# Expert up-projection pipeline: a spare PSUM bank for the last tile of chunk 0, reordered chunk 1, and one row turn per place

A Trainium2 kernel in raw Bass, reviewed for correctness before it was run.

## The reference

~~~python
import numpy as np
import jax
import jax.numpy as jnp
def _softmax(x, axis=-1):
    return jax.nn.softmax(x, axis=axis)
def _gelu(x):
    return jax.nn.gelu(x, approximate=True)
def _silu(x):
    return jax.nn.silu(x)
def _sigmoid(x):
    return jax.nn.sigmoid(x)
def _layernorm(x, axis=-1, eps=1e-05):
    m = jnp.mean(x, axis=axis, keepdims=True)
    v = jnp.var(x, axis=axis, keepdims=True)
    return (x - m) / jnp.sqrt(v + eps)
def _scatter_add(tgt, idx, src, axis=0):
    return tgt.at[idx].add(src)
def _segment_sum(src, seg, n):
    return jax.ops.segment_sum(src, seg, n)
kernel_name = 'mk_prb_d1_jaxref_r4_4d53b1'
def setup_inputs(seed: int=0):
    np.random.seed(seed)
    _w = jnp.asarray
    def _L0_attn_setup():
        import jax, jax.numpy as jnp
        import numpy as np
        DECAY_CONSTANT = 1.0
        def _build_decay_matrices(weight, decay_value, S, dtype):
            i = jnp.arange(S)[:, None]
            j = jnp.arange(S)[None, :]
            mask = j >= i
            e = jnp.where(mask, (j - i).astype(dtype), jnp.asarray(0.0, dtype))
            dv0 = jnp.clip(decay_value[0, 0], 0.9, 1.0).astype(dtype)
            dv1 = jnp.clip(decay_value[1, 0], 0.9, 1.0).astype(dtype)
            w0 = weight[0].astype(dtype)
            w1 = weight[1].astype(dtype)
            Wr = jnp.where(mask, w0[:, None] * (dv0 ** e / DECAY_CONSTANT), jnp.asarray(0.0, dtype))
            Wc = jnp.where(mask, w1[None, :] * dv1 ** (e / DECAY_CONSTANT), jnp.asarray(0.0, dtype))
            return (Wr, Wc)
        key = jax.random.key(seed)
        kx, kw = jax.random.split(key)
        B, E, S = (4, 512, 512)
        x = jax.random.normal(kx, (B, E, S), dtype=jnp.float32)
        weight = jax.random.normal(kw, (2, S), dtype=jnp.float32)
        bias = jnp.zeros((S,), dtype=jnp.float32)
        decay_value = jnp.ones((2, 1), dtype=jnp.float32)
        return {'x': x, 'weight': weight, 'bias': bias, 'decay_value': decay_value}
    _L0_attn_in = _L0_attn_setup()
    def _L0_ffn_setup():
        import jax, jax.numpy as jnp
        import numpy as np
        E = 8
        TOP_K = 2
        D = 512
        M = 1792
        B, S = (2, 512)
        key = jax.random.key(seed)
        kx, kg, k1, k2, k3 = jax.random.split(key, 5)
        x = jax.random.normal(kx, (B, S, D), dtype=jnp.float32)
        gate_w = jax.random.normal(kg, (D, E), dtype=jnp.float32) / np.sqrt(D)
        w1 = jax.random.normal(k1, (E, D, M), dtype=jnp.float32) / np.sqrt(D)
        w2 = jax.random.normal(k2, (E, M, D), dtype=jnp.float32) / np.sqrt(M)
        w3 = jax.random.normal(k3, (E, D, M), dtype=jnp.float32) / np.sqrt(D)
        return {'x': x, 'gate_w': gate_w, 'w1': w1, 'w2': w2, 'w3': w3}
    _L0_ffn_in = _L0_ffn_setup()
    _d = {'L0_attn_x': _L0_attn_in['x'], 'L0_attn_weight': _L0_attn_in['weight'], 'L0_attn_bias': _L0_attn_in['bias'], 'L0_attn_decay_value': _L0_attn_in['decay_value'], 'L0_ffn_gate_w': _L0_ffn_in['gate_w'], 'L0_ffn_w1': _L0_ffn_in['w1'], 'L0_ffn_w2': _L0_ffn_in['w2'], 'L0_ffn_w3': _L0_ffn_in['w3']}
    _x0 = _d['L0_attn_x']
    _d['L0_attn_x'] = jax.random.normal(jax.random.fold_in(jax.random.key(seed), 1), (2, 1024, 512), dtype=_x0.dtype)
    del _x0
    return _d
def reference(L0_attn_x, L0_attn_weight, L0_attn_bias, L0_attn_decay_value, L0_ffn_gate_w, L0_ffn_w1, L0_ffn_w2, L0_ffn_w3):
    def _L0_attn_ref(x, weight, bias, decay_value):
        import jax, jax.numpy as jnp
        import numpy as np
        DECAY_CONSTANT = 1.0
        def _build_decay_matrices(weight, decay_value, S, dtype):
            i = jnp.arange(S)[:, None]
            j = jnp.arange(S)[None, :]
            mask = j >= i
            e = jnp.where(mask, (j - i).astype(dtype), jnp.asarray(0.0, dtype))
            dv0 = jnp.clip(decay_value[0, 0], 0.9, 1.0).astype(dtype)
            dv1 = jnp.clip(decay_value[1, 0], 0.9, 1.0).astype(dtype)
            w0 = weight[0].astype(dtype)
            w1 = weight[1].astype(dtype)
            Wr = jnp.where(mask, w0[:, None] * (dv0 ** e / DECAY_CONSTANT), jnp.asarray(0.0, dtype))
            Wc = jnp.where(mask, w1[None, :] * dv1 ** (e / DECAY_CONSTANT), jnp.asarray(0.0, dtype))
            return (Wr, Wc)
        B, E, S = x.shape
        Wr, Wc = _build_decay_matrices(weight, decay_value, S, x.dtype)
        out = jnp.einsum('bes,st->bet', x, Wr + Wc)
        out = out + bias.astype(x.dtype)
        return out
    def _L0_ffn_ref(x, gate_w, w1, w2, w3):
        import jax, jax.numpy as jnp
        import numpy as np
        E = 8
        TOP_K = 2
        D = 512
        M = 1792
        B, S = (2, 512)
        b, s, d = x.shape
        x_flat = x.reshape(-1, d)
        router_logits = x_flat @ gate_w
        router_probs = jax.nn.softmax(router_logits, axis=-1)
        topk_w, topk_idx = jax.lax.top_k(router_probs, TOP_K)
        topk_w = topk_w / jnp.sum(topk_w, axis=-1, keepdims=True)
        idx_flat = topk_idx.reshape(-1)
        sort_idx = jnp.argsort(idx_flat)
        x_rep_sort = jnp.take(x_flat, sort_idx // TOP_K, axis=0)
        group_sizes = jnp.bincount(idx_flat, length=E).astype(jnp.int32)
        h = jax.lax.ragged_dot(x_rep_sort, w1, group_sizes)
        h = jax.nn.silu(h) * jax.lax.ragged_dot(x_rep_sort, w3, group_sizes)
        out_sort = jax.lax.ragged_dot(h, w2, group_sizes)
        inv_sort_idx = jnp.argsort(sort_idx)
        out_rep = jnp.take(out_sort, inv_sort_idx, axis=0).reshape(-1, TOP_K, d)
        out = jnp.einsum('tkd,tk->td', out_rep, topk_w)
        return out.reshape(b, s, d)
    x = L0_attn_x
    xn = _layernorm(x, axis=-1)
    x = x + _L0_attn_ref(xn, L0_attn_weight, L0_attn_bias, L0_attn_decay_value) + _L0_ffn_ref(xn, L0_ffn_gate_w, L0_ffn_w1, L0_ffn_w2, L0_ffn_w3)
    return x
_drawn_inputs = setup_inputs
def setup_inputs(seed=0):
    import zlib
    import numpy as np
    out = dict(_drawn_inputs(seed))
    spreads = {'L0_attn_bias': (0.0, 0.289), 'L0_attn_decay_value': (1.0, 0.2)}
    factors = {}
    for name, (base, spread) in spreads.items():
        noise = np.random.default_rng([zlib.crc32(name.encode()), seed]).standard_normal(out[name].shape)
        drawn = base * np.exp(spread * noise) if base else spread * noise
        out[name] = jnp.asarray(drawn.astype(out[name].dtype))
    for name, factor in factors.items():
        out[name] = (out[name] * factor).astype(out[name].dtype)
    return out
~~~

## The kernel before

This version passed the check below.

Parts that the change does not touch are left out, as marked.

~~~python
from contextlib import ExitStack
import concourse.bass as bass
from concourse import mybir
F32 = mybir.dt.float32
F32R = mybir.dt.float32r
I32 = mybir.dt.int32
U32 = mybir.dt.uint32
ALU = mybir.AluOpType
ACT = mybir.ActivationFunctionType
AX_X = mybir.AxisListType.X
ds = bass.ds
P = 128
TOP_K = 2
EPS = 1e-5
TPS = 5
RAW_BUF = [0, 1, 2, 0, 1, 2, 1]
W13_BUF = [0, 1, 2, 0, 1, 2, 3]
W2_BUF = [0, 1, 2, 0, 1, 2, 3]
def reuse_distance(bufs):
    n = len(bufs)
    return [next(d for d in range(1, n + 1) if bufs[(c - d) % n] == bufs[c]) for c in range(n)]
def decay_moe_kernel(nc, x, weight, bias, decay_value, gate_w, w1, w2, w3, out):
    B, S, D = x.shape
    T = B * S
    E, _, M = w1.shape
    NT = T // P
    DC = D // P
    MC = M // len(RAW_BUF)
    NCH = M // MC
    MP = MC // P
    SLOTS = TPS * P
    NS = (TOP_K * T + E * (SLOTS - 1)) // SLOTS
    NST = NS + 1
    NTAB = NST * TPS
    G = 4
    NG = NT // G
    NKT = TOP_K * NT
    PICK = 8
    MAX_SB = -(-T // SLOTS)
    W13 = DC * 2 * MC
    W2E = MP * D
    RAW_DIST, W2_DIST = map(reuse_distance, (RAW_BUF, W2_BUF))
    def w2_used(k):
        q, r = divmod(k, NCH)
        return q * (NCH - 1) + r + 1 if r < NCH - 1 else (q + 1) * (NCH - 1) + 1
    RAW_CREDIT = 1 + max(RAW_DIST[n % NCH] - n - 1 for n in range(2, NCH + 2))
    USED_CREDIT = 1 + max(-w2_used(n - W2_DIST[n % NCH]) for n in range(1, NCH + 1))
    DECAY_CREDIT = 2
    XN_CREDIT = 16
    BASE_CREDIT = 4
    G_CREDIT = 2
    GT_CREDIT = 1
    Y_CREDIT = 1
# ... lines 54 to 56 left out
    xn_dram = nc.dram_tensor("xn_rows", (T + P, D), F32).ap()
    xn_tiles = xn_dram[0:T, :].rearrange("(t p) d -> t p d", p=P)
    ctx = ExitStack()
    with ctx:
        ctx.enter_context(nc.allow_non_contiguous_dma(reason="small vectors"))
        at = [nc.sbuf_base + (-nc.sbuf_base) % 64]
        def place(name, shape, dt, offset=None):
# ... lines 64 to 66 left out
            if offset is None:
                offset = at[0]
                at[0] += size + (-size) % 64
            return nc.alloc_sbuf_tensor_at(name, shape, dt, offset=offset)
        raw_at, raw = [], []
        for b in range(3):
# ... lines 73 to 96 left out
        o = x_at
        silu, g, gT_hi, gT_lo, y = [], [], [], [], []
        for j in range(2):
            silu.append(place(f"silu{j}", [P, MC], F32, o)); o += 4 * MC
        for j in range(TPS):
            g.append(place(f"g{j}", [P, MC], F32, o)); o += 4 * MC
        for j in range(TPS):
            gT_hi.append(place(f"gT_hi{j}", [P, MP, P], F32R, o)); o += 4 * MC
            gT_lo.append(place(f"gT_lo{j}", [P, MP, P], F32R, o)); o += 4 * MC
        assert o <= x_at + 4 * (NT - G) * D
        o = x_at + 4 * (NT - TPS) * D
# ... lines 108 to 117 left out
        xn = [place(f"xn{q}", [P, D], F32, xg_at + 4 * D * q) for q in range(G)]
        assert G <= TPS and NKT * 2 * NTAB <= TPS * 2 * D
        xnT = place("xnT", [P, NT, DC, P], F32, w13_at[2])
        assert NT * D <= 4 * W13
# ... lines 122 to 135 left out
        w0_col = place("w0_col", [P, DC], F32)
        gate = place("gate", [P, DC, E], F32)
        stats = place("stats", [P, NT, 6], F32)
        mv = place("mv", [P, NT, 2], F32)
# ... lines 140 to 144 left out
        R = [place(f"route{n}", [P, NT, E], F32) for n in range(8)]
        V = [place(f"route_v{n}", [P, NT], F32) for n in range(8)]
        C = [place(f"count{n}", [P, E], F32) for n in range(8)]
        Q = [place(f"sb_tab{n}", [P, NST, E], F32) for n in range(3)]
# ... lines 149 to 163 left out
        def psum(name):
            return ctx.enter_context(nc.psum_tensor(name, [P, D], F32))
        ab = [psum(f"ab{b}") for b in range(2)]
        gT_ps = psum("gT_ps")
        out_ps = [psum(f"out_ps{j}") for j in range(TPS)]
        decay_ps = [gT_ps, out_ps[TPS - 1]]
        logitsT_ps = [out_ps[1], out_ps[2]]
        logits = out_ps[0][:, 0:NT * E]
# ... lines 172 to 174 left out
        def sem(name):
            return ctx.enter_context(nc.semaphore(name))
# ... lines 177 to 187 left out
        xn_ready = sem("xn_ready")
        xn_stored = [sem(f"xn_stored{q}") for q in range(G)]
        xnT_full = sem("xnT_full")
        xnT_ready = sem("xnT_ready")
        logitsT_full = sem("logitsT_full")
        logitsT_ready = sem("logitsT_ready")
        logits_full = sem("logits_full")
        decay_full = sem("decay_full")
        decay_out_ready = sem("decay_out_ready")
        bias_added = sem("bias_added")
        base_ready = sem("base_ready")
        base_stored = sem("base_stored")
        last_base_stored = sem("last_base_stored")
        spare_stored = sem("spare_stored")
        shifted_ready = sem("shifted_ready")
        exp_ready = sem("exp_ready")
        chosen_ready = sem("chosen_ready")
        prefix_full = sem("prefix_full")
        tab_ready = sem("tab_ready")
        pick_ready = sem("pick_ready")
        table_full = sem("table_full")
        ids_ready = sem("ids_ready")
        raw_loaded = [sem(f"raw_loaded{b}") for b in range(3)]
        hi13_done = sem("hi13_done")
        hi2_done = sem("hi2_done")
        lo13_done = sem("lo13_done")
        lo2_done = sem("lo2_done")
        chunk_used = sem("chunk_used")
        ids_copied = sem("ids_copied")
        gathered = [sem(f"gathered{j}") for j in range(TPS)]
        xT_full = sem("xT_full")
        xT_hi_done = sem("xT_hi_done")
        xT_ready = sem("xT_ready")
        ab_full = sem("ab_full")
        silu_ready = sem("silu_ready")
        g_ready = sem("g_ready")
        gT_full = sem("gT_full")
        gT_hi_done = sem("gT_hi_done")
        gT_ready = sem("gT_ready")
        out_full = sem("out_full")
        y_ready = sem("y_ready")
        y_added = sem("y_added")
        TURN_AT = [(0, 1)] + [(n,) for n in range(2, TPS)] + [()]
        NT_ROW, EXPERT_ROW = 0, 1
        def tiles_of(eng, s):
            return eng.value_load(tab[0:1, NT_ROW, ds(s, 1)], min_val=0, max_val=TPS)
        def expert_of(eng, s):
            return eng.value_load(tab[0:1, EXPERT_ROW, ds(s, 1)], min_val=0, max_val=E - 1)
        def for_tiles(eng, nt, body, between=None):
            for j in reversed(range(TPS)):
                if j:
                    with eng.If(nt > j):
                        body(j)
                else:
                    body(j)
                if between:
                    between(TPS - 1 - j)
        def bc(ap, shape):
            return ap.to_broadcast(shape)
        block = ctx.enter_context(nc.Block())
        @block.sync
        def _(sp):
            sp.dma_start(dv[:, :], decay_value.rearrange("k a -> a k").to_broadcast([P, 2])).then_inc(dv_loaded, 16)
            sp.dma_start(w1_row[:, :], weight[1:2, :].to_broadcast([P, D])).then_inc(w1_loaded, 16)
            for n in range(NG):
                sp.dma_start(xs[:, n * G:(n + 1) * G, :], x_tiles[n]).then_inc(x_loaded[n], 16)
                if n == 0:
                    sp.dma_start(w0_col[:, :], weight[0, :].rearrange("(k p) -> p k", p=P)).then_inc(w0_loaded, 16)
                    sp.dma_start(gate[:, :, :], gate_w.rearrange("(k p) e -> p k e", p=P)).then_inc(gate_loaded, 16)
                    sp.dma_start(bias_row[:, :], bias.rearrange("(a d) -> a d", a=1).to_broadcast([P, D]))\
                        .then_inc(bias_loaded, 16)
            with sp.Fori(0, NG) as i:
                for q in range(G):
                    sp.wait_ge(xn_ready, i * G + q + 1)
                    sp.dma_start(xn_tiles[ds(i * G + q, 1)].rearrange("a p d -> (a p) d"),
                                 xn[q][:, :]).then_inc(xn_stored[q], 16)
            sp.wait_ge(tab_ready, 1)
            def load_chunk(expert, c, buf):
                w13_dst = raw[buf][:, 0:W13].rearrange("p (k h m) -> p k h m", k=DC, h=2)
                for h, w in enumerate((w1, w3)):
                    src = w[ds(expert, 1), :, c * MC:(c + 1) * MC].rearrange("a (k p) m -> (a p) k m", p=P)
                    sp.dma_start(w13_dst[:, :, h, :], src).then_inc(raw_loaded[buf], 16)
                src = w2[ds(expert, 1), c * MC:(c + 1) * MC, :].rearrange("a (k p) d -> (a p) k d", p=P)
                sp.dma_start(raw[buf][:, W13:W13 + W2E].rearrange("p (k d) -> p k d", k=MP), src)\
                    .then_inc(raw_loaded[buf], 16)
            expert = expert_of(sp, 0)
            for n in range(2):
                load_chunk(expert, n, RAW_BUF[n])
            sp.wait_ge(base_ready, NT + BASE_CREDIT)
            with sp.Fori(0, NS) as s:
                with sp.If(tiles_of(sp, s) > 0):
                    expert = expert_of(sp, s)
                    for n in range(2, NCH + 2):
                        c = n % NCH
                        sp.wait_ge(lo13_done, s * NCH + (n + 1 - RAW_DIST[c] + RAW_CREDIT))
                        sp.wait_ge(lo2_done, s * NCH + (n + 1 - RAW_DIST[c] + RAW_CREDIT))
                        if n == NCH:
                            expert = expert_of(sp, s + 1)
                        load_chunk(expert, c, RAW_BUF[c])
        @block.gpsimd
        def _(pool):
# ... lines 289 to 336 left out
            def gather(s):
                pool.tensor_copy(gather_ids[:, :], ids[:, ds(s * TPS, TPS)]).then_inc(ids_copied, 1)
                pool.reg_add(copies, copies, 1)
                for j in reversed(range(TPS)):
                    pool.wait_ge(spare_stored, 32)
# ... lines 342 to 356 left out
            with pool.Fori(0, NS) as s:
                nt = tiles_of(pool, s)
                with pool.If(nt > 0):
                    for n in range(1, NCH + 1):
# ... lines 361 to 364 left out
                        if n == 1:
                            with pool.If(s > 0):
                                pool.wait_ge(y_added, added)
                            pool.tensor_copy(scatter_ids[:, :], ids[:, ds(s * TPS, TPS)]).then_inc(ids_copied, 1)
                            pool.reg_add(copies, copies, 1)
                            pool.wait_ge(ids_copied, copies)
                    def add(j):
                        pool.reg_add(computed, computed, 1)
                        pool.reg_add(added, added, 16)
                        pool.wait_ge(spare_stored, 32)
                        pool.wait_ge(y_ready, computed)
# ... lines 376 to 380 left out
        def _(act):
            act.wait_ge(consts_ready, 12)
            def turned_out(t, q):
                act.wait_ge(xnT_full, t + 1)
                act.activation(xnT[:, ds(t, 1), :, :].rearrange("p a k t -> p (a k t)"), ab[q % 2][:, :], ACT.Copy)\
                    .then_inc(xnT_ready, 1)
            def root(n):
# ... lines 388 to 392 left out
            for n in range(NG):
                for q in range(G):
                    turned_out(n * G + q, q)
                if n + 1 < NG:
                    root(n + 1)
                else:
                    act.wait_ge(base_ready, 1)
                    act.activation(scrap[:, 6:7], scrap[:, 5:6], ACT.Exp)
                act.wait_ge(logitsT_full, n + 1)
                act.activation(logitsT[0:E, n * G * P:(n + 1) * G * P], logitsT_ps[n % 2][0:E, :], ACT.Copy)\
                    .then_inc(logitsT_ready, 1)
            act.wait_ge(shifted_ready, 1)
            act.activation(R[1][:, :, :], R[0][:, :, :], ACT.Exp).then_inc(exp_ready, 1)
            act.wait_ge(y_ready, Y_CREDIT)
            act.activation(scrap[:, 4:5], scrap[:, 3:4], ACT.Silu)
            def decayed_out(i, q):
                act.wait_ge(decay_full, i * G + q + 1)
                act.wait_ge(base_ready, i * G + (q + 1 - G + BASE_CREDIT))
                act.activation(decay_out[q][:, :], decay_ps[q % 2][:, :], ACT.Copy).then_inc(decay_out_ready, 1)
            with act.Fori(0, NG - 1) as i:
                for q in range(G):
                    decayed_out(i, q)
            def hi13(s, n, h):
                c = n % NCH
                b = RAW_BUF[c]
                loads = sum(RAW_BUF[m % NCH] == b for m in range(n + 1))
                act.wait_ge(raw_loaded[b], s * (48 * RAW_BUF.count(b)) + 48 * loads)
                part = slice(h * W13 // 2, (h + 1) * W13 // 2)
                act.activation(w13_hi[W13_BUF[c]][:, part], raw[b][:, part], ACT.Copy).then_inc(hi13_done, 1)
            def hi2(s, n):
                c = n % NCH
                if n:
                    act.wait_ge(chunk_used, s * (NCH - 1) + (w2_used(n - W2_DIST[c]) + USED_CREDIT))
                act.activation(w2_hi[W2_BUF[c]][:, :], raw[RAW_BUF[c]][:, W13:W13 + W2E], ACT.Copy)\
                    .then_inc(hi2_done, 1)
            def turn_hi(s, n):
                j = TPS - 1 - n
                act.wait_ge(xT_full, s * TPS + (n + 1))
                act.activation(xT_hi[j][:, :, :].rearrange("p k t -> p (k t)"), ab[j % 2][:, :], ACT.Copy)\
                    .then_inc(xT_hi_done, 1)
            for h in range(2):
                hi13(0, 0, h)
            hi2(0, 0)
            act.wait_ge(table_full, 1)
            for h in range(2):
                hi13(0, 1, h)
            for q in range(G):
                decayed_out(NG - 1, q)
            for n in range(TPS):
                turn_hi(0, n)
            act.wait_ge(base_stored, 16 * (NG - 1))
            units = act.alloc_register("act_units")
            turned = act.alloc_register("act_turned")
            tiles = act.alloc_register("act_tiles")
            for r in (units, turned, tiles):
                act.reg_mov(r, 0)
            with act.Fori(0, NS) as s:
                nt = tiles_of(act, s)
                with act.If(nt > 0):
                    for step in range(NCH + 1):
                        def unit(j):
                            if step > 0:
                                act.reg_add(turned, turned, 1)
                                act.wait_ge(gT_full, turned)
                                act.activation(gT_hi[j][:, :, :].rearrange("p k t -> p (k t)"),
                                               gT_ps[:, 0:MC], ACT.Copy).then_inc(gT_hi_done, 1)
                            if step < NCH:
                                act.reg_add(units, units, 1)
                                act.wait_ge(ab_full, units)
                                act.activation(silu[j % 2][:, :], ab[j % 2][:, 0:MC], ACT.Silu)\
                                    .then_inc(silu_ready, 1)
                        def split(place):
                            if step == NCH:
                                for n in TURN_AT[place]:
                                    turn_hi(s + 1, n)
                            elif place == TPS - 1:
                                for h in range(2):
                                    hi13(s, step + 2, h)
                                hi2(s, step + 1)
                        for_tiles(act, nt, unit, split)
                    def result(j):
                        act.reg_add(tiles, tiles, 1)
                        act.wait_ge(out_full, tiles)
                        act.wait_ge(last_base_stored, 16)
                        act.wait_ge(ids_copied, s * 2 + 2)
                        act.activation(y[j][:, :], out_ps[j][:, :], ACT.Copy,
                                       scale=slot_w[:, ds(s * TPS + j, 1)]).then_inc(y_ready, 1)
                    for_tiles(act, nt, result)
        @block.vector
        def _(dve):
            steps = [0]
            def step_of(ins):
                steps[0] += 1
                ins.then_inc(dve_step, 1)
                return steps[0]
            def chain(ins):
                dve.wait_ge(dve_step, step_of(ins))
            dve.memset(scrap[:, 8:9], 0.0).then_inc(decay_out_ready, DECAY_CREDIT)
            dve.memset(scrap[:, 9:10], 0.0).then_inc(lo13_done, RAW_CREDIT)
            dve.memset(scrap[:, 10:11], 0.0).then_inc(g_ready, G_CREDIT)
            dve.memset(scrap[:, 11:12], 0.0).then_inc(gT_ready, GT_CREDIT)
            for q in range(G):
                dve.memset(scrap[:, 12 + q:13 + q], 0.0).then_inc(xn_stored[q], XN_CREDIT)
            dve.wait_ge(dv_loaded, 16)
            chain(dve.tensor_scalar(dv[:, :], dv[:, :], 0.9, 1.0, ALU.max, ALU.min))
            dve.wait_ge(consts_ready, 12)
            for k in range(2):
                last = dve.tensor_tensor_scan(power[k][:, :], bc(dv[:, k:k + 1], [P, D]), diagonal[:, :], 0.0,
                                              ALU.mult, ALU.add)
            chain(last)
            dve.wait_ge(w1_loaded, 16)
            for k in range(DC):
                n = D - k * P
                last = dve.tensor_tensor(decay[:, k, 0:n], power[1][:, 0:n], w1_row[:, k * P:D], ALU.mult)
            chain(last)
            def variances(n):
                dve.wait_ge(x_loaded[n], 16)
                tiles = range(n * G, (n + 1) * G)
                done = [step_of(dve.bn_stats(stats[:, t, :], xs[:, t, :])) for t in tiles]
                for t, count in zip(tiles, done):
                    dve.wait_ge(dve_step, count)
                    last = dve.bn_aggr(mv[:, t, :], stats[:, t, :])
                last.then_inc(var_ready, 1)
            def normalize(n):
                part = slice(n * G, (n + 1) * G)
                dve.wait_ge(var_ready, n + 1)
                dve.wait_ge(sd_ready, n + 1)
                chain(dve.reciprocal(rs[:, part], sd[:, part]))
                chain(dve.scalar_tensor_tensor(nt1[:, part], mv[:, part, 1], EPS, rs[:, part], ALU.add, ALU.mult))
                chain(dve.scalar_tensor_tensor(nt1[:, part], nt1[:, part], -0.5, rs[:, part], ALU.mult, ALU.mult))
                chain(dve.scalar_tensor_tensor(rstd[:, part], nt1[:, part], 1.5, rs[:, part], ALU.add, ALU.mult))
                for q in range(G):
                    t = n * G + q
# ... lines 526 to 541 left out
            def over_e(v):
                return bc(v[:, :].unsqueeze(2), te)
            def by_e(v):
                return bc(v[:, :].unsqueeze(1), te)
            dve.wait_ge(logits_full, NG)
            lg = logits.rearrange("p (t e) -> p t e", e=E)
# ... lines 548 to 589 left out
            while k < E:
                dve.tensor_copy(b[:, 0:k], a[:, 0:k])
                chain(dve.tensor_tensor(b[:, k:E], a[:, k:E], a[:, 0:E - k], ALU.add))
                a, b, k = b, spare_c.pop() if spare_c else None, 2 * k
            sb_end = a
            first_sb = C[6]
# ... lines 596 to 615 left out
            for k, hot in enumerate((4, 6)):
                last = step_of(dve.tensor_tensor(R[3 + 2 * k][:, :, :], R[hot][:, :, :], rank[:, :, :], ALU.mult))
            dve.wait_ge(dve_step, last)
            for k in range(TOP_K):
                last = step_of(dve.tensor_reduce(slot_f[:, k, :], R[3 + 2 * k][:, :, :], AX_X, ALU.add))
            dve.wait_ge(dve_step, last)
            chain(dve.tensor_copy(slot_i[:, :, :], slot_f[:, :, :]))
            lanes = P - 1
# ... lines 624 to 628 left out
            for k in range(TOP_K):
                for t in range(0, NT, PICK):
                    part, kt = slice(t, t + PICK), slice(k * NT + t, k * NT + t + PICK)
                    lane_shape, tile_shape = [P, PICK, P], [P, PICK, NTAB]
                    def along(v):
                        return bc(v.unsqueeze(2), tile_shape)
                    chain(dve.tensor_tensor(pick_tile[:, kt, 0, :], bc(lane_iota[:, 0:NTAB].unsqueeze(1), tile_shape),
                                            along(tile_f[:, k, part]), ALU.is_equal))
                    chain(dve.tensor_tensor(pick_tile[:, kt, 1, :], pick_tile[:, kt, 0, :],
                                            along(top_w[:, k, part]), ALU.mult))
                    dve.tensor_tensor(pick_tile[:, kt, 0, :], pick_tile[:, kt, 0, :],
                                      along(token1[:, part]), ALU.mult)
                    dve.tensor_tensor(pick_lane[:, kt, :], bc(lane_iota[:, :].unsqueeze(1), lane_shape),
                                      bc(lane_f[:, k, part].unsqueeze(2), lane_shape),
                                      ALU.is_equal).then_inc(pick_ready, 1)
            def lo13(c, s, n, h):
                part = slice(h * W13 // 2, (h + 1) * W13 // 2)
                dve.wait_ge(hi13_done, s * (2 * NCH) + (2 * n + h + 1))
                ins = dve.tensor_tensor(w13_lo[W13_BUF[c]][:, part], raw[RAW_BUF[c]][:, part],
                                        w13_hi[W13_BUF[c]][:, part].bitcast(F32), ALU.subtract)
                if h == 1:
                    ins.then_inc(lo13_done, 1)
            dve.wait_ge(table_full, 1)
            id1 = table_ps[:, 0:NTAB]
            dve.tensor_copy(slot_w[:, :], table_ps[:, NTAB:2 * NTAB])
            dve.tensor_scalar(id_f[0][:, :], id1, 0.0, spare[:, 0:1], ALU.is_equal, ALU.mult)
            chain(dve.tensor_scalar(id_f[1][:, :], id1, -1.0, 0.0, ALU.add, ALU.max))
            chain(dve.tensor_tensor(id_f[2][:, :], id_f[0][:, :], id_f[1][:, :], ALU.add))
            dve.tensor_copy(ids[:, :], id_f[2][:, :]).then_inc(ids_ready, 1)
            for n in range(2):
                for h in range(2):
                    lo13(n, 0, n, h)
            def turn_lo(s, n):
                j = TPS - 1 - n
                dve.wait_ge(xT_hi_done, s * TPS + (n + 1))
                dve.tensor_tensor(xT_lo[j][:, :, :].rearrange("p k t -> p (k t)"), ab[j % 2][:, :],
                                  xT_hi[j][:, :, :].rearrange("p k t -> p (k t)").bitcast(F32),
                                  ALU.subtract).then_inc(xT_ready, 1)
            for n in range(TPS):
                turn_lo(0, n)
            units = dve.alloc_register("dve_units")
            turned = dve.alloc_register("dve_turned")
            dve.reg_mov(units, 0)
            dve.reg_mov(turned, 0)
            with dve.Fori(0, NS) as s:
                nt = tiles_of(dve, s)
                with dve.If(nt > 0):
                    for step in range(NCH + 1):
                        def unit(j):
                            if step > 0:
                                dve.reg_add(turned, turned, 1)
                                dve.wait_ge(gT_hi_done, turned)
                                dve.tensor_tensor(gT_lo[j][:, :, :].rearrange("p k t -> p (k t)"),
                                                  gT_ps[:, 0:MC],
                                                  gT_hi[j][:, :, :].rearrange("p k t -> p (k t)").bitcast(F32),
                                                  ALU.subtract).then_inc(gT_ready, 1)
                            if step < NCH:
                                dve.reg_add(units, units, 1)
                                dve.wait_ge(silu_ready, units)
                                dve.tensor_tensor(g[j][:, :], ab[j % 2][:, MC:2 * MC], silu[j % 2][:, :],
                                                  ALU.mult).then_inc(g_ready, 1)
                        def split(place):
                            n = step + 2
                            if step == NCH:
                                for n in TURN_AT[place]:
                                    turn_lo(s + 1, n)
                            elif place == TPS - 1:
                                for h in range(2):
                                    lo13(n % NCH, s, n, h)
                        for_tiles(dve, nt, unit, split)
        @block.tensor
        def _(pe):
            def turn(dst, src, *done):
                for k in range(DC):
                    last = pe.transpose(dst[:, k * P:(k + 1) * P], src[:, k * P:(k + 1) * P], ident[:, :])
                last.then_inc(*done)
            pe.wait_ge(consts_ready, 12)
            pe.wait_ge(gate_loaded, 16)
            def turn_xn(t):
                pe.wait_ge(xn_ready, t + 1)
                if t >= 2:
                    pe.wait_ge(xnT_ready, t - 1)
                turn(ab[t % 2], xn[t % G], xnT_full, 1)
            def turn_logits(n):
                pe.wait_ge(logitsT_ready, n + 1)
                for t in range(n * G, (n + 1) * G):
                    last = pe.transpose(logits[:, t * E:(t + 1) * E], logitsT[0:E, t * P:(t + 1) * P],
                                        ident[0:E, 0:E])
                last.then_inc(logits_full, 1)
            for n in range(NG):
                for t in range(n * G, (n + 1) * G):
                    turn_xn(t)
                if n >= 1:
                    turn_logits(n - 1)
                pe.wait_ge(xnT_ready, (n + 1) * G)
                for k in range(DC):
                    last = pe.matmul(logitsT_ps[n % 2][0:E, :].rearrange("e (q t) -> e q t", q=G), gate[:, k, :],
                                     xnT[:, n * G:(n + 1) * G, k, :], start=(k == 0), stop=(k == DC - 1))
                last.then_inc(logitsT_full, 1)
            turn_logits(NG - 1)
            pe.wait_ge(decay_ready, DC)
            def decay_product(t):
                pe.wait_ge(decay_out_ready, t - 1 + DECAY_CREDIT)
                for k in range(DC):
                    last = pe.matmul(decay_ps[t % 2][:, k * P:D], xnT[:, t, k, :], decay[:, k, 0:D - k * P],
                                     start=(k == 0), stop=(k == DC - 1), skip_group_check=True)
                last.then_inc(decay_full, 1)
            PREFIX_AT, TABLE_AT = 3, NT - G
            for t in range(PREFIX_AT):
                decay_product(t)
            pe.wait_ge(chosen_ready, 1)
            chosen = R[7][:, :, :].rearrange("p t e -> p (t e)")
            pe.matmul(prefix_ps, before[:, :], chosen, start=True, stop=True)
            pe.matmul(total_ps, ones[:, :], chosen, start=True, stop=True).then_inc(prefix_full, 1)
            for t in range(PREFIX_AT, TABLE_AT):
                decay_product(t)
            for kt in range(NKT):
                pe.wait_ge(pick_ready, kt // PICK + 1)
                last = pe.matmul(table_ps, pick_lane[:, kt, :],
                                 pick_tile[:, kt, :, :].rearrange("p a n -> p (a n)"),
                                 start=(kt == 0), stop=(kt == NKT - 1))
            last.then_inc(table_full, 1)
            for t in range(TABLE_AT, NT):
                decay_product(t)
            def turn_rows(s, n):
                j = TPS - 1 - n
                pe.wait_ge(gathered[j], s * 16 + 16)
                if n >= 2:
                    pe.wait_ge(xT_ready, s * TPS + (n - 1))
                turn(ab[j % 2], xg[j], xT_full, 1)
            for n in range(TPS):
                turn_rows(0, n)
            before_last = pe.alloc_register("before_last")
            all_g = pe.alloc_register("all_g")
            all_gT = pe.alloc_register("all_gT")
            this_gT = pe.alloc_register("this_gT")
            tiles = pe.alloc_register("tiles")
            for r, start in ((before_last, G_CREDIT - 1), (all_g, G_CREDIT), (all_gT, GT_CREDIT),
                             (this_gT, GT_CREDIT + 1), (tiles, Y_CREDIT)):
                pe.reg_mov(r, start)
            def turn_g(j):
                pe.wait_ge(gT_ready, all_gT)
                for k in range(MP):
                    last = pe.transpose(gT_ps[:, k * P:(k + 1) * P], g[j][:, k * P:(k + 1) * P], ident[:, :])
                last.then_inc(gT_full, 1)
                pe.reg_add(all_gT, all_gT, 1)
            def up(c, j):
                w_hi, w_lo = w13_hi[W13_BUF[c]], w13_lo[W13_BUF[c]]
                pe.wait_ge(g_ready, before_last)
                n = 0
                for k in range(DC):
                    part = slice(k * 2 * MC, (k + 1) * 2 * MC)
                    for lhs, rhs in ((xT_hi, w_hi), (xT_hi, w_lo), (xT_lo, w_hi)):
                        last = pe.matmul(ab[j % 2][:, :], lhs[j][:, k, :], rhs[:, part],
                                         start=(n == 0), stop=(n == 3 * DC - 1))
                        n += 1
                last.then_inc(ab_full, 1)
                pe.reg_add(before_last, before_last, 1)
                pe.reg_add(all_g, all_g, 1)
            def down(c, j):
                v_hi, v_lo = w2_hi[W2_BUF[c]], w2_lo[W2_BUF[c]]
                pe.wait_ge(gT_ready, this_gT)
                pe.reg_add(this_gT, this_gT, 1)
                n = 0
                for k in range(MP):
                    part = slice(k * D, (k + 1) * D)
                    for lhs, rhs in ((gT_hi, v_hi), (gT_hi, v_lo), (gT_lo, v_hi)):
                        last = pe.matmul(out_ps[j][:, :], lhs[j][:, k, :], rhs[:, part],
                                         start=(c == 0 and n == 0),
                                         stop=(c == NCH - 1 and n == 3 * MP - 1))
                        n += 1
                if c == NCH - 1:
                    last.then_inc(out_full, 1)
                    pe.reg_add(tiles, tiles, 1)
                elif j == 0:
                    last.then_inc(chunk_used, 1)
            with pe.Fori(0, NS) as s:
                nt = tiles_of(pe, s)
                with pe.If(nt > 0):
                    for step in range(NCH):
                        pe.wait_ge(g_ready, all_g)
                        pe.wait_ge(lo13_done, s * NCH + (step + 1 + RAW_CREDIT))
                        if step == 0:
                            pe.wait_ge(xT_ready, s * TPS + TPS)
                        def unit(j):
                            if step > 0:
                                turn_g(j)
                            up(step, j)
                        for_tiles(pe, nt, unit)
                        if step > 0:
                            pe.wait_ge(lo2_done, s * NCH + (step + RAW_CREDIT))
                            if step == 1:
                                pe.wait_ge(y_ready, tiles)
                            for_tiles(pe, nt, lambda j: down(step - 1, j))
                    pe.wait_ge(g_ready, all_g)
                    pe.wait_ge(lo2_done, s * NCH + (NCH + RAW_CREDIT))
                    def finish(place):
                        if place:
                            tile = TPS - place
                            with pe.If(nt > tile):
                                down(NCH - 1, tile)
                        for n in TURN_AT[place]:
                            turn_rows(s + 1, n)
                    for_tiles(pe, nt, turn_g, finish)
                    down(NCH - 1, 0)
_INS = ['L0_attn_x', 'L0_attn_weight', 'L0_attn_bias', 'L0_attn_decay_value', 'L0_ffn_gate_w',
        'L0_ffn_w1', 'L0_ffn_w2', 'L0_ffn_w3']
def kernel(**inputs):
    import numpy as _np
    import concourse.bacc as _bacc
    from concourse import mybir as _mybir
    from concourse.bass_utils import run_bass_kernel_spmd as _run
    nc = _bacc.Bacc("TRN2", target_bir_lowering=False, num_devices=1)
    arrays, args = {}, []
    for name in _INS:
        a = _np.ascontiguousarray(inputs[name])
        arrays[f"in_{name}_dram"] = a
        args.append(nc.dram_tensor(f"in_{name}_dram", a.shape, _mybir.dt.from_np(a.dtype), kind="ExternalInput").ap())
    B, S, D = inputs['L0_attn_x'].shape
    out = nc.dram_tensor("out_0_dram", (B * S + 128, D), _mybir.dt.from_np(_np.dtype('float32')),
                         kind="ExternalOutput").ap()
    decay_moe_kernel(nc, *args, out)
    r = _run(nc, [arrays], core_ids=[0])
    return r.results[0]["out_0_dram"][:B * S].reshape(B, S, D)
~~~

## The change

The change removes a TensorE stall between the first and second weight chunk of each superblock. The last tile of chunk 0 writes its up-projection into `gT_ps`, which is idle then, so the first product of chunk 1 can start in `ab` while that tile is still being gated. In chunk 1 each tile runs its product first and its transpose second, with ScalarE reordered to match. The next superblock's row turns are spread one per place, so the last one follows the final use of `gT_ps`.

~~~diff
--- before.py
+++ after.py
@@ -226,9 +226,8 @@
         gT_ready = sem("gT_ready")
         out_full = sem("out_full")
         y_ready = sem("y_ready")
         y_added = sem("y_added")
-        TURN_AT = [(0, 1)] + [(n,) for n in range(2, TPS)] + [()]
         NT_ROW, EXPERT_ROW = 0, 1
         def tiles_of(eng, s):
             return eng.value_load(tab[0:1, NT_ROW, ds(s, 1)], min_val=0, max_val=TPS)
         def expert_of(eng, s):
@@ -241,8 +240,10 @@
                 else:
                     body(j)
                 if between:
                     between(TPS - 1 - j)
+        def up_bank(step, j):
+            return gT_ps if step == 0 and j == 0 else ab[j % 2]
         def bc(ap, shape):
             return ap.to_broadcast(shape)
         block = ctx.enter_context(nc.Block())
         @block.sync
@@ -449,23 +450,28 @@
             with act.Fori(0, NS) as s:
                 nt = tiles_of(act, s)
                 with act.If(nt > 0):
                     for step in range(NCH + 1):
+                        def gate(j):
+                            act.reg_add(units, units, 1)
+                            act.wait_ge(ab_full, units)
+                            act.activation(silu[j % 2][:, :], up_bank(step, j)[:, 0:MC], ACT.Silu)\
+                                .then_inc(silu_ready, 1)
+                        def split_g(j):
+                            act.reg_add(turned, turned, 1)
+                            act.wait_ge(gT_full, turned)
+                            act.activation(gT_hi[j][:, :, :].rearrange("p k t -> p (k t)"),
+                                           gT_ps[:, 0:MC], ACT.Copy).then_inc(gT_hi_done, 1)
                         def unit(j):
+                            if step == 1:
+                                gate(j)
                             if step > 0:
-                                act.reg_add(turned, turned, 1)
-                                act.wait_ge(gT_full, turned)
-                                act.activation(gT_hi[j][:, :, :].rearrange("p k t -> p (k t)"),
-                                               gT_ps[:, 0:MC], ACT.Copy).then_inc(gT_hi_done, 1)
-                            if step < NCH:
-                                act.reg_add(units, units, 1)
-                                act.wait_ge(ab_full, units)
-                                act.activation(silu[j % 2][:, :], ab[j % 2][:, 0:MC], ACT.Silu)\
-                                    .then_inc(silu_ready, 1)
+                                split_g(j)
+                            if step != 1 and step < NCH:
+                                gate(j)
                         def split(place):
                             if step == NCH:
-                                for n in TURN_AT[place]:
-                                    turn_hi(s + 1, n)
+                                turn_hi(s + 1, place)
                             elif place == TPS - 1:
                                 for h in range(2):
                                     hi13(s, step + 2, h)
                                 hi2(s, step + 1)
@@ -684,15 +690,14 @@
                                                   ALU.subtract).then_inc(gT_ready, 1)
                             if step < NCH:
                                 dve.reg_add(units, units, 1)
                                 dve.wait_ge(silu_ready, units)
-                                dve.tensor_tensor(g[j][:, :], ab[j % 2][:, MC:2 * MC], silu[j % 2][:, :],
+                                dve.tensor_tensor(g[j][:, :], up_bank(step, j)[:, MC:2 * MC], silu[j % 2][:, :],
                                                   ALU.mult).then_inc(g_ready, 1)
                         def split(place):
                             n = step + 2
                             if step == NCH:
-                                for n in TURN_AT[place]:
-                                    turn_lo(s + 1, n)
+                                turn_lo(s + 1, place)
                             elif place == TPS - 1:
                                 for h in range(2):
                                     lo13(n % NCH, s, n, h)
                         for_tiles(dve, nt, unit, split)
@@ -778,9 +783,9 @@
                 n = 0
                 for k in range(DC):
                     part = slice(k * 2 * MC, (k + 1) * 2 * MC)
                     for lhs, rhs in ((xT_hi, w_hi), (xT_hi, w_lo), (xT_lo, w_hi)):
-                        last = pe.matmul(ab[j % 2][:, :], lhs[j][:, k, :], rhs[:, part],
+                        last = pe.matmul(up_bank(c, j)[:, :], lhs[j][:, k, :], rhs[:, part],
                                          start=(n == 0), stop=(n == 3 * DC - 1))
                         n += 1
                 last.then_inc(ab_full, 1)
                 pe.reg_add(before_last, before_last, 1)
@@ -805,16 +810,20 @@
             with pe.Fori(0, NS) as s:
                 nt = tiles_of(pe, s)
                 with pe.If(nt > 0):
                     for step in range(NCH):
-                        pe.wait_ge(g_ready, all_g)
+                        if step != 1:
+                            pe.wait_ge(g_ready, all_g)
                         pe.wait_ge(lo13_done, s * NCH + (step + 1 + RAW_CREDIT))
                         if step == 0:
                             pe.wait_ge(xT_ready, s * TPS + TPS)
                         def unit(j):
-                            if step > 0:
+                            if step > 1:
                                 turn_g(j)
                             up(step, j)
+                            if step == 1:
+                                pe.wait_ge(g_ready, before_last)
+                                turn_g(j)
                         for_tiles(pe, nt, unit)
                         if step > 0:
                             pe.wait_ge(lo2_done, s * NCH + (step + RAW_CREDIT))
                             if step == 1:
@@ -822,14 +831,13 @@
                             for_tiles(pe, nt, lambda j: down(step - 1, j))
                     pe.wait_ge(g_ready, all_g)
                     pe.wait_ge(lo2_done, s * NCH + (NCH + RAW_CREDIT))
                     def finish(place):
+                        turn_rows(s + 1, place)
                         if place:
                             tile = TPS - place
                             with pe.If(nt > tile):
                                 down(NCH - 1, tile)
-                        for n in TURN_AT[place]:
-                            turn_rows(s + 1, n)
                     for_tiles(pe, nt, turn_g, finish)
                     down(NCH - 1, 0)
 _INS = ['L0_attn_x', 'L0_attn_weight', 'L0_attn_bias', 'L0_attn_decay_value', 'L0_ffn_gate_w',
         'L0_ffn_w1', 'L0_ffn_w2', 'L0_ffn_w3']
~~~

## The check

The check is the build for the chip, then a run in the instruction-level simulator with its race detector on. The run must end, and the outputs must be finite and agree with the reference within bounds. The ways it can end:

A. it passes
B. a data race: two accesses to the same memory (SBUF, PSUM or DRAM) that nothing orders, a PSUM bank conflict among them
C. a semaphore race: a wait that different increments can meet, or an increment or clear that is not ordered with a wait and can change what the wait sees
D. deadlock or hang: instructions wait on each other for ever, whether the build finds the cycle, the simulator stops, or the run times out
E. NaN or inf turns up in an output or on the way
F. wrong values: finite, but they differ from the reference by more than the check allows
G. a read of memory that was never written or still holds another tile's data, or an access out of bounds
H. the build refuses the kernel: no space, an operand or instruction that the hardware rules do not allow, or a check of the builder such as low-precision accumulation
I. the chip stops the program with an error

## The review, before the run

Numbers used: MC=256, NCH=7, TPS=5, G_CREDIT=2, GT_CREDIT=1. Number the up units from 0. Unit u waits `g_ready >= before_last` = u+1, so u-1 gates are done, the newest being unit u-2.

**`gT_ps` as up bank (step 0, j=0).** Safe.
- Its previous readers are ScalarE `split_g(0)` and VectorE's `gT_lo[0]` subtraction at step 7. VectorE now runs `turn_lo(s + 1, 4)` after that subtraction, and PE waits `xT_ready, s * TPS + TPS`.
- On the first trip the same wait follows `decayed_out`, through `turn_hi` and `turn_lo`.
- At step 1, after its up, PE waits `g_ready >= before_last`, now u+2. Unit u-1, the tile in `gT_ps`, has then been gated before `turn_g` overwrites the bank.

**`ab` banks at the step 0 to 1 boundary, where `if step != 1` drops the `all_g` wait.** Safe.
- nt=5: step 0 uses ab0, ab1, ab0, ab1, gT_ps. Step 1 opens on ab0, last used by j=2, which is gated.
- nt=4: it opens on ab1, last used by j=1, which is unit u-2 and gated.
- nt=1: ab0 was last used by the row turns, which `xT_ready` covers.

**`silu[j % 2]` at the same boundary.** This place deserves the least trust. The bank moved through `up_bank`, but the SBUF buffer is still chosen by `j % 2`.
- With nt=5, step 0 ends at j=0 (unit u-1). ScalarE writes `silu[0]`, and VectorE reads it in `up_bank(step, j)[:, MC:2 * MC], silu[j % 2]`.
- Step 1 opens at j=4 (unit u), and ScalarE's `gate(4)` writes `silu[0]` again after `act.wait_ge(ab_full, units)`.
- That `ab_full` comes from up u, whose wait proves gates only through u-2. The wait that proves gate u-1 comes after up u has signalled, so it does not hold ScalarE back.
- Other waits on the path do not help. PE's `lo13_done` for chunk 1 was met before step 0. ScalarE's `hi13(s, 2)` needs a raw load credited by the previous trip's chunk 5. `hi2(s, 1)` needs `chunk_used` from the previous trip's chunk 4.
- So VectorE's read and ScalarE's overwrite of `silu[0]` have no order between them. Before the change the `all_g` wait at every step start supplied it.
- Even nt is fine: nt=4 opens on `silu[1]`, whose last reader is unit u-2. Odd nt is exposed.
- Odd nt is effectively certain. There are 4096 picks over 8 experts, a mean of 512, so unless all counts equal exactly 512 some expert exceeds 512. Its first superblock then has five tiles.
- In time, twelve matmuls and three ScalarE weight copies probably separate the accesses, so values would likely stay right. A happens-before detector still reports it.

**Later units of step 1.** Safe. `gate(2)` reuses `silu[0]` after up(1,2), which waits for the gate of j=4.

**`g[j]`, `gT_hi`, `gT_lo`.** Safe. VectorE still waits `gT_hi_done` before rewriting `g[j]`. Each `turn_g` follows the earlier downs in PE order.

**Deadlock in step 1.** None found. PE runs up(j), waits for the previous gate, then `turn_g(j)`. ScalarE runs gate then split. VectorE does `gT_lo` then `g`, and both inputs have been issued by then.

**Row turns.** PE, ScalarE and VectorE all use `place` 0..4. Counts remain five per trip, and `all_g` is awaited before `ab` is reused.

**Counts.** One `ab_full`, `silu_ready` and `g_ready` per unit, and one `gT_full` per turn, as before. Each has a single producing engine.

**Names, shapes, numerics.** The local `gate` function in the ScalarE block shadows the tensor there only; PE and SP keep theirs. `gT_ps` is [128, 512], matching 2*MC. The arithmetic is unchanged.

Chances: A 10%, B 82%, C 2%, D 3%, E 0.5%, F 1%, G 0.5%, H 0.5%, I 0.5%.

Forecast: B

## The result

The version failed with a data race.

~~~text
RaceCondition: Single-core race (core 0)
WRITE(silu0_77) without proper synchronization with prior op READ(silu0_77) which is DVE instruction #186, but this WRITE is only synchronized with DVE instructions through #185.
Prior Instruction I-1832 : DVE TensorTensor wait:S[silu_ready]>=R[DVE_dve_units] out=[dt.float32@g0_79_set:[[256, 128], [1, 256]]] in=[dt.float32@gT_ps_set+256:[[512, 128], [1, 256]], dt.float32@silu0_77_set:[[256, 128], [1, 256]]] op=AluOpType.mult  update:S[g_ready]++1
Current Instruction I-959 : ACT Activation wait:S[ab_full]>=R[Activation_act_units] out=[dt.float32@silu0_77_set:[[256, 128], [1, 256]]] in=[dt.float32@ab0_set:[[512, 128], [1, 256]], 0, 1, 0] func=ActivationFunctionType.Silu  update:S[silu_ready]++1
~~~

## The repair

A later version passed the same check. Against the failing version:

~~~diff
--- before.py
+++ after.py
@@ -90,19 +90,19 @@
         decay = place("decay", [P, DC, D], F32, o + 16 * D)
         zeros = place("zeros", [P, D], F32, o + (16 + 4 * DC) * D)
         diagonal = place("diagonal", [P, D], F32, o + (20 + 4 * DC) * D)
         ones_row = place("ones_row", [P, D], F32, o + (24 + 4 * DC) * D)
         assert (28 + 4 * DC) * D <= at[0] - o
         x_at = at[0]
         xs = place("xs", [P, NT, D], F32)
         o = x_at
         silu, g, gT_hi, gT_lo, y = [], [], [], [], []
-        for j in range(2):
+        for j in range(3):
             silu.append(place(f"silu{j}", [P, MC], F32, o)); o += 4 * MC
         for j in range(TPS):
             g.append(place(f"g{j}", [P, MC], F32, o)); o += 4 * MC
         for j in range(TPS):
             gT_hi.append(place(f"gT_hi{j}", [P, MP, P], F32R, o)); o += 4 * MC
             gT_lo.append(place(f"gT_lo{j}", [P, MP, P], F32R, o)); o += 4 * MC
         assert o <= x_at + 4 * (NT - G) * D
         o = x_at + 4 * (NT - TPS) * D
         for j in range(TPS):
@@ -237,18 +237,20 @@
                 if j:
                     with eng.If(nt > j):
                         body(j)
                 else:
                     body(j)
                 if between:
                     between(TPS - 1 - j)
         def up_bank(step, j):
             return gT_ps if step == 0 and j == 0 else ab[j % 2]
+        def silu_of(step, j):
+            return silu[2 if step == 0 and j == 0 else j % 2]
         def bc(ap, shape):
             return ap.to_broadcast(shape)
         block = ctx.enter_context(nc.Block())
         @block.sync
         def _(sp):
             sp.dma_start(dv[:, :], decay_value.rearrange("k a -> a k").to_broadcast([P, 2])).then_inc(dv_loaded, 16)
             sp.dma_start(w1_row[:, :], weight[1:2, :].to_broadcast([P, D])).then_inc(w1_loaded, 16)
             for n in range(NG):
                 sp.dma_start(xs[:, n * G:(n + 1) * G, :], x_tiles[n]).then_inc(x_loaded[n], 16)
@@ -448,19 +450,19 @@
             for r in (units, turned, tiles):
                 act.reg_mov(r, 0)
             with act.Fori(0, NS) as s:
                 nt = tiles_of(act, s)
                 with act.If(nt > 0):
                     for step in range(NCH + 1):
                         def gate(j):
                             act.reg_add(units, units, 1)
                             act.wait_ge(ab_full, units)
-                            act.activation(silu[j % 2][:, :], up_bank(step, j)[:, 0:MC], ACT.Silu)\
+                            act.activation(silu_of(step, j)[:, :], up_bank(step, j)[:, 0:MC], ACT.Silu)\
                                 .then_inc(silu_ready, 1)
                         def split_g(j):
                             act.reg_add(turned, turned, 1)
                             act.wait_ge(gT_full, turned)
                             act.activation(gT_hi[j][:, :, :].rearrange("p k t -> p (k t)"),
                                            gT_ps[:, 0:MC], ACT.Copy).then_inc(gT_hi_done, 1)
                         def unit(j):
                             if step == 1:
                                 gate(j)
@@ -685,19 +687,20 @@
                                 dve.reg_add(turned, turned, 1)
                                 dve.wait_ge(gT_hi_done, turned)
                                 dve.tensor_tensor(gT_lo[j][:, :, :].rearrange("p k t -> p (k t)"),
                                                   gT_ps[:, 0:MC],
                                                   gT_hi[j][:, :, :].rearrange("p k t -> p (k t)").bitcast(F32),
                                                   ALU.subtract).then_inc(gT_ready, 1)
                             if step < NCH:
                                 dve.reg_add(units, units, 1)
                                 dve.wait_ge(silu_ready, units)
-                                dve.tensor_tensor(g[j][:, :], up_bank(step, j)[:, MC:2 * MC], silu[j % 2][:, :],
+                                dve.tensor_tensor(g[j][:, :], up_bank(step, j)[:, MC:2 * MC],
+                                                  silu_of(step, j)[:, :],
                                                   ALU.mult).then_inc(g_ready, 1)
                         def split(place):
                             n = step + 2
                             if step == NCH:
                                 turn_lo(s + 1, place)
                             elif place == TPS - 1:
                                 for h in range(2):
                                     lo13(n % NCH, s, n, h)
                         for_tiles(dve, nt, unit, split)
~~~

## Which parts matter

Each of these was run through the same check:

- only the part of the repair at lines 99 to 99 (from `for j in range(2):`) of the failing version: failed with a data race, as before
- only the part of the repair at lines 246 to 246 (from `def bc(ap, shape):`) of the failing version: failed with a data race, as before
- the repair without its part at lines 99 to 99 (from `for j in range(2):`) of the failing version: was refused by the build ("IndexError: list index out of range /   line 241, in for_tiles: body(j) /   line 472, in unit: gate(j)")
- the repair without its part at lines 457 to 457 (from `act.activation(silu[j % 2][:, :], up_bank(step, j)[:, 0:MC], ACT.Silu)`) of the failing version: read memory that it had not written, or went out of bounds ("RuntimeError: Attempt to read data for sbuf tensor silu2_79 (id: 36) accessed memory that's potentially conflicting with /   - xs_76 (line 70, ")
- the repair without its part at lines 694 to 694 (from `dve.tensor_tensor(g[j][:, :], up_bank(step, j)[:, MC:2 * MC], silu[j %`) of the failing version: failed with a data race, as before

## Why

The fault lies between three places. `up_bank` moves the last tile of chunk 0 into `gT_ps`, but both engines still pick the gating buffer with `silu[j % 2]`. At the same time TensorE drops its full wait at the start of chunk 1: `if step != 1:` now guards `pe.wait_ge(g_ready, all_g)`.

Number the up units from 0 across tiles and chunks.

- `g_ready` starts at `G_CREDIT` = 2, and VectorE's multiply adds one per unit.
- `before_last` starts at 1 and rises by one per `up`, so unit u waits `g_ready >= u+1`. That proves u-1 multiplies, the newest being unit u-2.
- The old wait used `all_g`, which is u+2 before unit u. It proved every earlier multiply, unit u-1 included.

Take five tiles.

1. The last unit of step 0, j=0, is unit u-1. ScalarE writes `silu[0]`. VectorE is to multiply `gT_ps` columns 256 to 511 by `silu[0]` into `g[0]`.
2. TensorE runs unit u, step 1 with j=4, into `ab[0]`. Its wait proves multiplies only through unit u-2. Its last matmul increments `ab_full`.
3. ScalarE waits for that `ab_full` and writes `silu[0]` again.

No chain of semaphores runs from the multiply of unit u-1 to that write. The new `pe.wait_ge(g_ready, before_last)` in step 1 does cover unit u-1, but it comes after unit u has raised `ab_full`.

The tool's message is this pair. The prior read takes `gT_ps_set+256` and `silu0_77_set` and writes `g0_79_set`, which only step 0 with j=0 does. The write reads `ab0_set` and writes `silu0_77_set`, so its j is even. Later units of step 1 are ordered by their own `before_last` wait and later steps by `all_g`. It must therefore be the first unit of step 1 with an odd tile count. The message's #186 against #185 fits "all but the newest multiply".

**The repair.** It adds a third buffer, and `silu_of` gives it to step 0, j=0 on both sides. `silu[0]` at the first unit of step 1 was then last read at least two units earlier, which the existing wait proves. With one tile, its last reader lies in an earlier trip. `silu[2]` is written again only in a later non-empty trip, after the full waits. This is a cure: the two accesses no longer share memory. The weaker TensorE wait stays, and so does the overlap it allows.

**The parts.**

- `range(3)` alone, or the new function alone, still races, because no instruction uses the buffer.
- Without `range(3)` the build stops on the list index.
- Without ScalarE's line, VectorE reads a `silu2` that ScalarE never filled, and the simulator reports its bytes as conflicting with `xs`.
- Without VectorE's line, it keeps reading `silu[0]` at step 0, j=0, and the race remains.

So the allocation and both uses are needed together. Leaving out only `def silu_of` was not run. The reordered row turns, ScalarE's new order in chunk 1 and the use of `gT_ps` as an up bank are unchanged in the passing version.

Restoring `all_g` at step 1 should also order the pair, at the cost of the stall (not run).

The evidence does not settle which pair was reported in the run without VectorE's line.

## On a chip

The hazard is real on a chip: the Trainium skill's architecture page says the engines run independently and are ordered only by semaphores, so a late multiply would use chunk 1's gate values in `g[0]` of chunk 0. By the code, unit u's twelve matmuls and ScalarE's `hi13` and `hi2` copies come after unit u-1's `ab_full` and before the second write, which gives the multiply time, so wrong values would probably be rare; no run above shows them.

## The review in hindsight

The review was right in letter, buffer and instruction pair. The deciding step was the question it put to `silu` on its own, apart from the banks: "The bank moved through `up_bank`, but the SBUF buffer is still chosen by `j % 2`."

It then turned the wait into a unit number ("whose wait proves gates only through u-2"). It also noticed that the wait which proves unit u-1 "comes after up u has signalled, so it does not hold ScalarE back". Without that second point, the added `g_ready` wait in step 1 looks like a replacement for the one removed.

Before settling, it looked for an accidental order through `lo13_done`, the raw loads and `chunk_used`, and traced each of them to work from before step 0. The tool's message names the same read and write, and the repair separates exactly that buffer. No real flaw shows in the argument.

## What to carry to other kernels

When a wait is weakened to gain overlap, list every buffer it protected, not only the one that was given a new home. Here the PSUM bank was moved and the SBUF buffer with the same `j % 2` index was not. Turn each remaining wait into "proves work through unit n", and check that it stands before the signal that releases the next writer. Do this at the boundary between steps for odd and even counts, since a two-way rotation that restarts there can hand the same buffer to neighbouring units.
